# A change to a kernel

A Trainium2 kernel in raw Bass. Each change is traced through the code before it is run; then its result is given, and at the end why.

## The inputs

From the reference program:

~~~python
kernel_name = 'mk_perceiver_d1_seqx_r4_7f30c4'
~~~

The reference program's inputs, by name, type and shape:

~~~text
x: float32 [16, 64, 256]
ctx_1024: float32 [16, 1024, 256]
L0_xattn_cos: float32 [1024, 32]
L0_xattn_sin: float32 [1024, 32]
L0_xattn_ln_lat_g: float32 [256]
L0_xattn_ln_lat_b: float32 [256]
L0_xattn_ln_ctx_g: float32 [256]
L0_xattn_ln_ctx_b: float32 [256]
L0_xattn_Wq: float32 [256, 1024]
L0_xattn_Wkv: float32 [256, 2048]
L0_xattn_Wo: float32 [1024, 256]
L0_xattn_bo: float32 [256]
L0_attn_Wqkv: float32 [768, 256]
L0_attn_bqkv: float32 [768]
L0_attn_Wout: float32 [256, 256]
L0_attn_bout: float32 [256]
L0_attn_proj: float32 [16, 16, 64]
L0_ffn_Wg: float32 [256, 8]
L0_ffn_W1: float32 [8, 256, 1024]
L0_ffn_b1: float32 [8, 1024]
L0_ffn_W2: float32 [8, 1024, 256]
L0_ffn_b2: float32 [8, 256]
~~~

## The kernel

This version passes the check below. Parts that the changes do not touch are left out, as marked.

~~~python
from contextlib import ExitStack
import numpy as np
import concourse.bass as bass
from concourse import mybir
F32 = mybir.dt.float32
F32R = mybir.dt.float32r
U32 = mybir.dt.uint32
I32 = mybir.dt.int32
ALU = mybir.AluOpType
ACT = mybir.ActivationFunctionType
P = 128
B, N, D = 16, 64, 256
S = 1024
H, DH = 16, 64
HALF = DH // 2
INNER = H * DH
KC = D // P
PAIRS = H // 2
ST = S // P
TOK = B * N
TT = TOK // P
STEPS = B * PAIRS
TILES = B * ST
EPS = 1e-5
# ... lines 25 to 27 left out
F = 1024
FT = F // P
E = 8
TOPK = 2
ROWS = P
GROUPS = (TOPK * TOK + E * (ROWS - 1)) // ROWS
GT = GROUPS + 1
AH, AD, AM = 16, 16, 64
CH = TOK // 2
APAIRS = AH // 2
WB, XB = 3, 3
def build(nc, x, ctx_1024, cos, sin, lat_g, lat_b, ctx_g, ctx_b, Wq, Wkv, Wo, bo, Wqkv, bqkv, Wout, bout, proj,
          Wg, W1, b1, W2, b2, out):
    with ExitStack() as ctx:
        def sem(name):
            return ctx.enter_context(nc.semaphore(name))
        def sb(name, shape, dt=F32, scope=ctx):
            return scope.enter_context(nc.sbuf_tensor(name, shape, dt))
        ident = sb("ident", [P, P])
        consts = sb("consts", [P, 8])
        vecs = sb("vecs", [P, 4, KC])
        bias = sb("bias", [P, 2, PAIRS])
        bst = sb("bst", [P, 2, 6])
        mv = sb("mv", [P, 2, 2])
        ve = sb("ve", [P, 2])
# ... lines 53 to 63 stand in the diff
        wv = sb("wv", [P, KC, INNER], F32, xattn)
        ctab = sb("ctab", [P, S], F32, xattn)
        stab = sb("stab", [P, S], F32, xattn)
        qs = sb("qs", [P, 2, PAIRS, N], F32, xattn)
# ... lines 68 to 89 left out
        pr = sb("pr", [P, S], F32, xattn)
# ... lines 91 to 142 stand in the diff
        top = sb("top", [P, TT, 8], F32, lin)
# ... lines 144 to 158 left out
        group_r = sb("group_r", [P, GT], F32, lin)
        group_at = sb("group_at", [P, GT], I32, lin)
        group_cmp = sb("group_cmp", [P, GT, E], F32, lin)
        group_f = sb("group_f", [P, GT], F32, lin)
# ... lines 163 to 168 stand in the diff
        flat = bank[:].rearrange("p a b -> p (a b)")
        psK, psS = flat[:, 0:1024], flat[:, 1024:2048]
        psZ, psT, psZT, psO = bank[:, 4], bank[:, 5], bank[:, 6], bank[:, 7]
        heads = bank[:, 2:4].rearrange("p h (t n) -> p h t n", n=N)
# ... lines 173 to 179 stand in the diff
        fill_done, fill_st, scattered, prefix_done, rank_ps, count_done, slot_done, group_done, chosen = (
            sem(n) for n in ("fill_done", "fill_st", "scattered", "prefix_done", "rank_ps", "count_done", "slot_done", "group_done", "chosen"))
        slot_step, total_ps = sem("slot_step"), sem("total_ps")
        no_done = sem("no_done")
        lin_consts, feat_w_zero, mask_done = sem("lin_consts"), sem("feat_w_zero"), sem("mask_done")
        vbd_zero, vbd_ones = sem("vbd_zero"), sem("vbd_ones")
        lw_ps, lw_done, vec2_ps, vec2_done = sem("lw_ps"), sem("lw_done"), sem("vec2_ps"), sem("vec2_done")
        l_bn, l_stats, l_var, l_rstd, xn_done = ([sem(f"{n}{c}") for c in range(2)] for n in ("l_bn", "l_stats", "l_var", "l_rstd", "xn_done"))
        xnT_ps, xnT_done, v_ps, v_done, qk_ps, qk_done = (sem(n) for n in ("xnT_ps", "xnT_done", "v_ps", "v_done", "qk_ps", "qk_done"))
        f_ps, f_done, am_ps, am_done, c_ps, rec_done, att_done = (sem(n) for n in ("f_ps", "f_done", "am_ps", "am_done", "c_ps", "rec_done", "att_done"))
        b1_done = sem("b1_done")
        den_done, attT_ps, attT_done, w_ps, x1b_done, x2_done = (sem(n) for n in ("den_done", "attT_ps", "attT_done", "w_ps", "x1b_done", "x2_done"))
        xfT_ps, xfT_done, logit_ps, logit_done = (sem(n) for n in ("xfT_ps", "xfT_done", "logit_ps", "logit_done"))
# ... lines 193 to 205 left out
        xT_ps, ct_hi_done, ct_lo_done, x_hi_done, x_lo_done = sem("xT_ps"), sem("ct_hi_done"), sem("ct_lo_done"), sem("x_hi_done"), sem("x_lo_done")
        k_ps, kw_done, ku_done, kr_done = sem("k_ps"), sem("kw_done"), sem("ku_done"), sem("kr_done")
        sw_ld = [sem(f"sw_ld{i}") for i in range(2)]
        qs_done = sem("qs_done")
        s_ps, exp_done, clamp_done, p_hi_done, p_lo_done = sem("s_ps"), sem("exp_done"), sem("clamp_done"), sem("p_hi_done"), sem("p_lo_done")
        z_ps, rz_done, zn_done, zt_ps, zts_done, o_ps, o_done = (sem(n) for n in ("z_ps", "rz_done", "zn_done", "zt_ps", "zts_done", "o_ps", "o_done"))
        y_ps, y_done, out_st, bo_ld, x2_ld, xbo_done = (sem(n) for n in ("y_ps", "y_done", "out_st", "bo_ld", "x2_ld", "xbo_done"))
# ... lines 213 to 215 left out
        def there(j):
            return 0 <= j < STEPS
        def expert_of(eng, g):
# ... lines 219 to 226 stand in the diff
        @block.sync
        def _(sp):
            def ctx_rows(b):
                return ctx_1024[b].rearrange("(p t) d -> p t d", t=ST)
            sp.dma_start(cs_raw[:, 0], cos.rearrange("(p t) i -> p t i", t=ST)).then_inc(cs_ld, 16)
# ... lines 232 to 236 left out
            sp.dma_start(wk_raw[:], kv[:, :, 0:INNER]).then_inc(wk_ld, 16)
# ... lines 238 to 248 stand in the diff
                    wait(sp, kw_done, j + 3)
                    for r in range(4):
                        to, of = r * HALF, (r ^ 1) * HALF
                        sp.dma_start(ksw[to:to + HALF, i], kw[of:of + HALF, i]).then_inc(sw_ld[i], 16)
                if j >= 0 and there(j):
                    o = j % 2 * N
                    sp.dma_start(x_slots[j * N:(j + 1) * N, :], fill[o:o + N, :]).then_inc(fill_st, 16)
                if j % PAIRS == 1 and there(j + 15):
                    p, n = j // PAIRS % 2, j // PAIRS + 2
                    wait(sp, xT_ps, ST * (n - 1))
                    wait(sp, x_lo_done, ST * (n - 1))
# ... lines 260 to 287 stand in the diff
                sp.wait_ge(x2_done, t + 1)
# ... lines 289 to 304 stand in the diff
            sp.wait_ge(group_done, 1)
# ... lines 306 to 308 left out
            sp.wait_ge(scattered, 16 * TOPK * TT)
# ... lines 310 to 325 left out
        def _(pool):
            pool.memset(ident[:], 1.0).then_inc(ident_done, 1)
            pool.wait_ge(ident_done, 1)
            pool.affine_select(out=ident[:], in_=ident[:], compare_op=ALU.is_equal, fill=0.0, base=0,
                               pattern=[[-1, P]], channel_multiplier=1).then_inc(ident_done, 1)
# ... lines 331 to 345 left out
            def step(j):
                if there(j + 1):
                    i = (j + 1) % 2
                    wait(pool, ku_done, j + 2)
                    wait(pool, clamp_done, j + 1)
                    pool.wait_ge(sw_ld[i], ((j + 1) // 2 + 1) * 64)
                    pool.tensor_tensor(kr[:, i], kr[:, i], ksw[:, i], ALU.add).then_inc(kr_done, 1)
                if there(j + 7):
                    b, t = place(j + 7)
                    wait(pool, x_hi_done, j + 8)
                    pool.tensor_tensor(x_lo[:, b, t], raw[:, b, t], x_hi[:, b, t, 0:D].bitcast(F32), ALU.subtract).then_inc(x_lo_done, 1)
                if there(j + 12):
                    i = (j + 12) % 2
                    wait(pool, stats_done, j + 13)
# ... lines 360 to 390 stand in the diff
                pool.wait_ge(l_var[c], t + 1)
# ... lines 392 to 398 stand in the diff
                if t == 0:
                    pool.wait_ge(fill_st, 16 * (STEPS + 1))
# ... lines 401 to 413 stand in the diff
            for g in range(GROUPS):
# ... lines 415 to 420 left out
        def _(act):
# ... lines 422 to 436 left out
            def step(j):
# ... lines 438 to 478 left out
            step(-3)
            step(-2)
            queries(PAIRS - 1)
            act.wait_ge(bias_ps, 2)
# ... lines 483 to 500 stand in the diff
                for r in range(4):
                    last = act.activation(qkT[:, t % 2, r], bank[:, 7, r * P:(r + 1) * P], ACT.Identity, bias=vecs2[:, E * FT + r:E * FT + r + 1])
                last.then_inc(qk_done, 1)
# ... lines 504 to 507 left out
            def attention_turned(t):
                act.wait_ge(attT_ps, t + 1)
                act.copy(attT[:, t % 2].rearrange("p b c -> p (b c)"), bank[:, 5, 0:D]).then_inc(attT_done, 1)
            def input_turned(t):
                act.wait_ge(xfT_ps, t + 1)
                act.copy(xfT[:, t % 2], bank[:, 5, 0:D]).then_inc(xfT_done, 1)
# ... lines 514 to 533 stand in the diff
                e = expert_of(act, g)
                act.copy(b1_now[:, g % 2], vecs2[:, bass.ds(e * FT, FT)]).then_inc(b1_done, 1)
            act.wait_ge(group_done, 1)
            bias_of(0)
            for g in range(GROUPS):
                if g + 1 < GROUPS:
                    if g >= 1:
                        act.wait_ge(relu_done, FT * g)
# ... lines 542 to 544 left out
                    act.wait_ge(e_ps, g - 1)
# ... lines 546 to 552 stand in the diff
            for c, v in ((2, -0.5), (3, EPS)):
# ... lines 554 to 583 left out
            def step(j):
# ... lines 585 to 640 left out
            step(-2)
            half_queries(PAIRS - 1)
            dve.wait_ge(q_act, PAIRS)
            dve.wait_ge(q_dve, PAIRS)
# ... lines 645 to 657 stand in the diff
                dve.bn_aggr(mom[:, c, t], st6[:, c, t]).then_inc(l_stats[c], 1)
            def normalise(c, t):
                dve.wait_ge(l_rstd[c], t + 1)
                dve.wait_ge(l_stats[c], t + 1)
                if c == 0 and t >= 2:
                    dve.wait_ge(xnT_ps, t - 1)
                for to in (xn_all[:, 0, t, 0:D], xn_all[:, 1, t, 0:D]) if c else (xn[:, t % 2],):
                    dve.tensor_scalar(to, raw[:, 0, t], mom[:, c, t, 0:1], rsd[:, c, t:t + 1], ALU.subtract, ALU.mult).then_inc(xn_done[c], 1)
            def projected(t):
                dve.wait_ge(y_ps, t + 1)
                dve.tensor_tensor(raw[:, 0, t], y_bank(t), raw[:, 0, t], ALU.add).then_inc(y_done, 1)
                dve.wait_ge(y_done, t + 1)
# ... lines 670 to 676 stand in the diff
                    rows, at = slice(b * N, (b + 1) * N), b * (AD + 1)
                    last = dve.tensor_tensor(vbd[rows, t % 2, :, at:at + AD], bank[rows, 6, 0:D].rearrange("p (h d) -> p h d", h=AH),
                                             v_bias[rows, :].rearrange("p (h d) -> p h d", h=AH), ALU.add)
                last.then_inc(v_done, 1)
            def masked(t):
                dve.wait_ge(am_ps, t + 1)
                for h in range(2):
                    dve.tensor_tensor(am[:, t % 2, h], bank[:, h].rearrange("p (g c) -> p g c", g=APAIRS),
                                      mask[:].unsqueeze(1).to_broadcast([P, APAIRS, N]), ALU.mult).then_inc(am_done, 1)
# ... lines 686 to 703 left out
            def gating(t):
# ... lines 705 to 729 left out
            def slots(t):
                if t < TT - 1:
                    gates(t)
                dve.wait_ge(rank_ps, t + 1)
                dve.tensor_tensor(of_slot[:, t], bank[:, 7, 0:E], slot_0[:], ALU.add).then_inc(slot_step, 1)
                dve.wait_ge(slot_step, 3 * t + 1)
                dve.tensor_tensor(slot_of[:, t], pick[:, :, t], of_slot[:, t].unsqueeze(1).to_broadcast([P, TOPK, E]), ALU.mult).then_inc(slot_step, 1)
                dve.wait_ge(slot_step, 3 * t + 2)
                dve.tensor_reduce(slot_f[:, :, t], slot_of[:, t], mybir.AxisListType.X, ALU.add).then_inc(slot_step, 1)
# ... lines 739 to 744 stand in the diff
                dve.wait_ge(mask_done, 4)
                dve.wait_ge(lin_consts, 1)
                dve.tensor_tensor(upto[:], iota[:, 0:E].unsqueeze(2).to_broadcast([P, E, E]), iota[:, 0:E].unsqueeze(1).to_broadcast([P, E, E]),
# ... lines 748 to 778 stand in the diff
            n = TOK // ROWS
            dve.tensor_tensor(n_over[:], rows_of.unsqueeze(2).to_broadcast([P, E, n]), group_steps[:].unsqueeze(1).to_broadcast([P, E, n]),
# ... lines 781 to 811 left out
            def rows_turned(g):
                dve.wait_ge(xs_ps, g + 1)
                dve.tensor_copy(xsT[:, g % 2], bank[:, 6 + g % 2, 0:D].rearrange("p (k c) -> p k c", k=KC)).then_inc(xsT_done, 1)
            def numbers_of(g):
                if g >= 2:
# ... lines 817 to 822 stand in the diff
                dve.wait_ge(gb2_done, g + 1)
                dve.wait_ge(e_ps, g + 1)
                dve.scalar_tensor_tensor(out=ys[:, g % 2], in0=bank[:, 4 + g % 2, 0:D], scalar=xs[:, g % XB, D + 1:D + 2], in1=gb2[:, g % 2],
                                         op0=ALU.mult, op1=ALU.add).then_inc(ys_done, 1)
# ... lines 827 to 834 left out
        def _(pe):
# ... lines 836 to 856 left out
            def step(j):
                if there(j):
# ... lines 859 to 863 left out
                    for t in range(ST):
                        for c in range(2):
                            at = t * P + c * N
# ... lines 867 to 944 left out
            step(-2)
            queries(PAIRS - 1)
            pe.wait_ge(wv_ld, 16)
            pe.wait_ge(bias_done, 1)
# ... lines 949 to 1011 stand in the diff
                pe.wait_ge(qk_done, t + 1)
# ... lines 1013 to 1026 left out
            def weighted(t):
                w = 2 * (AD + 1)
                pe.wait_ge(v_done, t + 1)
                pe.wait_ge(am_done, 2 * (t + 1))
                for g in range(APAIRS):
                    for h in range(2):
                        last = pe.matmul(bank[h * N:(h + 1) * N, 2, g * w:(g + 1) * w], am[:, t % 2, h, g], vbd[:, t % 2, 2 * g + h], start=True, stop=True)
                last.then_inc(c_ps, 1)
            def turn_att(t):
                pe.wait_ge(att_done, t + 1)
                for b in range(2):
                    last = pe.transpose(bank[:, 5, b * P:(b + 1) * P], att[:, t % 2, b], ident[:])
                last.then_inc(attT_ps, 1)
            def project(t):
                pe.wait_ge(attT_done, t + 1)
# ... lines 1042 to 1048 stand in the diff
                last.then_inc(w_ps, 1)
            def turn_input(t):
                pe.wait_ge(xn_done[1], 2 * t + 1)
                for k in range(KC):
                    last = pe.transpose(bank[:, 5, k * P:(k + 1) * P], xn_all[:, 0, t, k * P:(k + 1) * P], ident[:])
# ... lines 1054 to 1095 stand in the diff
            def rows_turned(g):
                pe.wait_ge(xs_ld[g % XB], 16 * (g // XB + 1))
# ... lines 1098 to 1106 left out
            for g in range(GROUPS):
                e = expert_of(pe, g)
                pe.wait_ge(w1_ld[g % WB], 16 * (g // WB + 1))
                pe.wait_ge(xsT_done, g + 1)
                for f in range(FT):
# ... lines 1112 to 1118 stand in the diff
                if g + 1 < GROUPS:
                    rows_turned(g + 1)
                if g >= 2:
# ... lines 1122 to 1128 stand in the diff
        'L0_xattn_ln_ctx_b', 'L0_xattn_Wq', 'L0_xattn_Wkv', 'L0_xattn_Wo', 'L0_xattn_bo', 'L0_attn_Wqkv', 'L0_attn_bqkv',
# ... lines 1130 to 1149 left out
~~~

## The check

Each version is built for the chip and then run in the instruction-level simulator with its race detector on. The run must end, and the outputs must be finite and agree with the reference within bounds. A version can fail by a data race, a semaphore race, a deadlock, NaN or inf, wrong values, a read of memory that it has not written, or a refusal by the build. The simulator fills memory that was never written with NaN and refuses most reads of bytes that still belong to an earlier tile.

## Change 1, to the kernel above

~~~diff
--- before.py
+++ after.py
@@ -53,11 +53,21 @@
         rstd = sb("rstd", [P, 2])
         rz = sb("rz", [P, 2])
         raw = sb("raw", [P, 2, ST, D])
-        wo = sb("wo", [P, PAIRS, D])
         fill = sb("fill", [P, D + 2])
         wout_raw = sb("wout_raw", [P, KC, D])
         vec_rows2 = sb("vec_rows2", [E * FT + 4, P])
         vecs2 = sb("vecs2", [P, E * FT + 4])
+        feat_w = sb("feat_w", [P, 2, P])
+        vbd = sb("vbd", [P, 2, AH, 2 * (AD + 1)])
+        v_bias = sb("v_bias", [P, D])
+        mask = sb("mask", [P, N])
+        square = sb("square", [P, P])
+        ones = sb("ones", [P, P])
+        iota = sb("iota", [P, GT])
+        before = sb("before", [P, TT + 1, E])
+        numbers = sb("numbers", [P, 1])
+        wg = sb("wg", [P, KC, E])
+        cvec = sb("cvec", [P, 2])
         xattn = ctx.enter_context(ExitStack())
         wk_hi = sb("wk_hi", [P, KC, INNER], F32R, xattn)
         wk_lo = sb("wk_lo", [P, KC, INNER], F32R, xattn)
@@ -91,52 +101,33 @@
         p_hi = sb("p_hi", [P, 2, S], F32R, xattn)
         p_lo = sb("p_lo", [P, 2, S], F32R, xattn)
         xl = raw[:, 1]
-        bo_all = raw[:, 1, 0]
         qo = sb("qo", [P, PAIRS, TOK], F32, xattn)
         xattn.close()
-        wqkv_raw = raw[:, 1, 1:7]
+        wqkv_raw = raw[:, 1, 0:6]
         lin = ctx.enter_context(ExitStack())
-        with ExitStack() as attn:
-            wqkvT = sb("wqkvT", [P, KC, 3 * D], F32, attn)
-            woutT = sb("woutT", [P, 2, D], F32, attn)
-            xn = sb("xn", [P, 2, D], F32, attn)
-            xnT = sb("xnT", [P, 2, KC, P], F32, attn)
-            att = sb("att", [P, 2, 2, P], F32, attn)
-            st6 = sb("st6", [P, 2, TT, 6], F32, attn)
-            mom = sb("mom", [P, 2, TT, 2], F32, attn)
-            vpe = sb("vpe", [P, 2, TT], F32, attn)
-            rsd = sb("rsd", [P, 2, TT], F32, attn)
-            cvec = sb("cvec", [P, 2], F32, attn)
-            rec = sb("rec", [P, 2, 2, APAIRS, 2], F32, attn)
-            xn_all = sb("xn_all", [P, TOPK, TT, D + 2], F32, attn)
-            sb("apart", [P, P], F32, attn)
-            feat_w = sb("feat_w", [P, 2, P], F32, attn)
-            mask = sb("mask", [P, N], F32, attn)
-            vbd = sb("vbd", [P, 2, AH, 2 * (AD + 1)], F32, attn)
-            qkT = sb("qkT", [P, 2, 4, P], F32, attn)
-            feat_q = sb("feat_q", [P, 2, 4, 2, P], F32, attn)
-            feat_k = sb("feat_k", [P, 2, 4, 2, P], F32, attn)
-            am = sb("am", [P, 2, 2, APAIRS, N], F32, attn)
-            attT = sb("attT", [P, 2, 2, P], F32, attn)
-            xfT = sb("xfT", [P, 2, D], F32, attn)
-            v_bias = sb("v_bias", [P, D], F32, attn)
-            bout_all = sb("bout_all", [P, D], F32, attn)
-        xs = sb("xs", [P, XB, D + 2], F32, lin)
+        xn = sb("xn", [P, 2, D], F32, lin)
+        xnT = sb("xnT", [P, 2, KC, P], F32, lin)
+        att = sb("att", [P, 2, 2, P], F32, lin)
+        attT = sb("attT", [P, 2, 2, P], F32, lin)
+        xfT = sb("xfT", [P, 2, D], F32, lin)
+        qkT = sb("qkT", [P, 2, 4, P], F32, lin)
+        st6 = sb("st6", [P, 2, TT, 6], F32, lin)
+        mom = sb("mom", [P, 2, TT, 2], F32, lin)
+        vpe = sb("vpe", [P, 2, TT], F32, lin)
+        rsd = sb("rsd", [P, 2, TT], F32, lin)
+        rec = sb("rec", [P, 2, 2, APAIRS, 2], F32, lin)
+        xn_all = sb("xn_all", [P, TOPK, TT, D + 2], F32, lin)
+        sb("low", [P, 256], F32, lin)
+        bo_all = sb("bo_all", [P, D], F32, lin)
+        bout_all = sb("bout_all", [P, D], F32, lin)
         xsT = sb("xsT", [P, 2, KC, ROWS], F32, lin)
-        gb2 = sb("gb2", [P, 2, D], F32, lin)
-        ys = sb("ys", [P, 2, D], F32, lin)
-        hT = sb("hT", [P, 2, FT, ROWS], F32, lin)
-        sb("below", [P, 15 * D], F32, lin)
-        w1 = sb("w1", [P, WB, KC, F], F32, lin)
-        sb("above", [P, 16 * D], F32, lin)
-        square = sb("square", [P, P], F32, lin)
-        ones = sb("ones", [P, P], F32, lin)
-        iota = sb("iota", [P, GT], F32, lin)
-        before = sb("before", [P, TT + 1, E], F32, lin)
-        numbers = sb("numbers", [P, 1], F32, lin)
+        wqkvT = sb("wqkvT", [P, KC, 3 * D], F32, lin)
+        woutT = sb("woutT", [P, 2, D], F32, lin)
+        feat_q = sb("feat_q", [P, 2, 4, 2, P], F32, lin)
+        wo = sb("wo", [P, PAIRS, D], F32, lin)
+        feat_k = sb("feat_k", [P, 2, 4, 2, P], F32, lin)
+        am = sb("am", [P, 2, 2, APAIRS, N], F32, lin)
         b1_now = sb("b1_now", [P, 2, FT], F32, lin)
-        wg = sb("wg", [P, KC, E], F32, lin)
-        b2_all = sb("b2_all", [P, E, D], F32, lin)
         upto = sb("upto", [P, E, E], F32, lin)
         group_steps = sb("group_steps", [P, TOK // ROWS], F32, lin)
         logit = sb("logit", [P, TT, E], F32, lin)
@@ -163,6 +154,12 @@
         group_expert = sb("group_expert", [P, GT], I32, lin)
         result_no = sb("result_no", [P, 2], U32, lin)
         w2_all = sb("w2_all", [P, E, FT, D], F32, lin)
+        b2_all = sb("b2_all", [P, E, D], F32, lin)
+        w1_two = sb("w1_two", [P, WB - 1, KC, F], F32, lin)
+        w1 = [w1_two[:, 0], w1_two[:, 1], wo[:].rearrange("p (k a) d -> p k (a d)", k=KC)]
+        xs = sb("xs", [P, XB, D + 2], F32, lin)
+        gb2 = sb("gb2", [P, 2, D], F32, lin)
+        ys = sb("ys", [P, 2, D], F32, lin)
         x_slots = nc.dram_tensor("x_slots", [E * TOK + ROWS, D + 2], F32, kind="Internal").ap()
         acc = nc.dram_tensor("acc", [TOK + ROWS, D], F32, kind="Internal").ap()
         bank = ctx.enter_context(nc.psum_tensor("bank", [P, 8, 512], F32))
@@ -173,7 +170,7 @@
         pr_by_head = pr[:].rearrange("p (t h n) -> p h t n", h=2, n=N)
         x_ld, wq_ld, wk_ld, wv_ld, wo_ld, cs_ld, vec_ld = (sem(n) for n in ("x_ld", "wq_ld", "wk_ld", "wv_ld", "wo_ld", "cs_ld", "vec_ld"))
         ctx_ld = [sem(f"ctx_ld{i}") for i in range(2)]
-        vec2_ld, lw_ld, misc_ld, proj_ld = (sem(n) for n in ("vec2_ld", "lw_ld", "misc_ld", "proj_ld"))
+        vec2_ld, wout_ld, wqkv_ld, misc_ld, b2_ld, proj_ld = (sem(n) for n in ("vec2_ld", "wout_ld", "wqkv_ld", "misc_ld", "b2_ld", "proj_ld"))
         w1_ld = [sem(f"w1_ld{i}") for i in range(WB)]
         xs_ld = [sem(f"xs_ld{i}") for i in range(XB)]
         w2_ld, acc_st, ys_st = sem("w2_ld"), sem("acc_st"), sem("ys_st")
@@ -219,8 +216,10 @@
             return eng.value_load(group_expert[0:1, g:g + 1], min_val=0, max_val=E - 1)
         def place(j):
             return (j // PAIRS) % 2, j % PAIRS
+        def hT(g, f):
+            return raw[:, 1, g % 2 * 4 + f // 2, f % 2 * ROWS:(f % 2 + 1) * ROWS]
         def y_bank(t):
-            return bank[:, 4 if t else 2, 0:D]
+            return bank[:, (2, 3)[t] if t < 2 else 4, 0:D]
         def q_bank(g, c):
             return bank[:, 6 + c if g == PAIRS - 1 else 2 - 2 * (g % 2) + c, :]
         block = ctx.enter_context(nc.Block())
@@ -238,11 +237,22 @@
             sp.dma_start(raw[:, 0], ctx_rows(0)).then_inc(ctx_ld[0], 16)
             sp.dma_start(wq_raw[:], Wq.rearrange("(k p) n -> p k n", p=P)).then_inc(wq_ld, 16)
             sp.dma_start(wv[:], kv[:, :, INNER:2 * INNER]).then_inc(wv_ld, 16)
-            sp.dma_start(wo[:], Wo.rearrange("(g p) n -> p g n", p=P)).then_inc(wo_ld, 16)
             sp.wait_ge(latT_ps, TT)
             sp.dma_start(raw[:, 1], ctx_rows(1)).then_inc(ctx_ld[1], 16)
             sp.wait_ge(fill_done, 2)
             sp.dma_start(x_slots[E * TOK:, :], fill[:]).then_inc(fill_st, 16)
+            for r in range(KC):
+                for h in range(2):
+                    sp.dma_start(wout_raw[:, r, h * P:(h + 1) * P].rearrange("p (g d) -> p g d", d=AD),
+                                 Wout[r * P:(r + 1) * P, :].rearrange("p (g h d) -> p h g d", h=2, d=AD)[:, h]).then_inc(wout_ld, 16)
+            sp.dma_start(vec_rows2[0:E * FT, :], b1.rearrange("e (f p) -> (e f) p", p=P)).then_inc(vec2_ld, 16)
+            sp.dma_start(vec_rows2[E * FT:, :], bqkv[0:2 * D].rearrange("(r p) -> r p", p=P)).then_inc(vec2_ld, 16)
+            sp.dma_start(v_bias[:], bqkv[2 * D:3 * D].partition_broadcast(P)).then_inc(misc_ld, 16)
+            sp.dma_start(wg[:], Wg.rearrange("(k p) e -> p k e", p=P)).then_inc(misc_ld, 16)
+            sp.wait_ge(feat_w_zero, 1)
+            for h in range(AH):
+                r = h % 8 * AD
+                sp.dma_start(feat_w[r:r + AD, h // 8, h % 2 * AM:(h % 2 + 1) * AM], proj[h]).then_inc(proj_ld, 16)
             def step(j):
                 if there(j + 2):
                     i = j % 2
@@ -260,28 +270,23 @@
                     sp.dma_start(raw[:, p], ctx_rows(n)).then_inc(ctx_ld[p], 16)
             for j in range(-2, 0):
                 step(j)
-            for j in range(STEPS + 3):
+            for j in range(STEPS):
                 step(j)
-            sp.wait_ge(x_lo_done, TILES)
-            sp.wait_ge(xT_ps, TILES)
-            sp.dma_start(bo_all, bo.partition_broadcast(P)).then_inc(bo_ld, 16)
-            sp.dma_start(raw[:, 0], x.rearrange("b n d -> (b n) d").rearrange("(t p) d -> p t d", p=P)).then_inc(x2_ld, 16)
-            sp.dma_start(wqkv_raw, Wqkv.rearrange("(r p) c -> p r c", p=P)).then_inc(lw_ld, 16)
-            for r in range(KC):
-                for h in range(2):
-                    sp.dma_start(wout_raw[:, r, h * P:(h + 1) * P].rearrange("p (g d) -> p g d", d=AD),
-                                 Wout[r * P:(r + 1) * P, :].rearrange("p (g h d) -> p h g d", h=2, d=AD)[:, h]).then_inc(lw_ld, 16)
-            sp.dma_start(vec_rows2[0:E * FT, :], b1.rearrange("e (f p) -> (e f) p", p=P)).then_inc(vec2_ld, 16)
-            sp.dma_start(vec_rows2[E * FT:, :], bqkv[0:2 * D].rearrange("(r p) -> r p", p=P)).then_inc(vec2_ld, 16)
-            sp.wait_ge(feat_w_zero, 1)
-            for h in range(AH):
-                r = h % 8 * AD
-                sp.dma_start(feat_w[r:r + AD, h // 8, h % 2 * AM:(h % 2 + 1) * AM], proj[h]).then_inc(proj_ld, 16)
+                if j == STEPS - 14:
+                    sp.wait_ge(x_lo_done, TILES - ST)
+                    sp.wait_ge(xT_ps, TILES - ST)
+                    sp.dma_start(raw[:, 0], x.rearrange("b n d -> (b n) d").rearrange("(t p) d -> p t d", p=P)).then_inc(x2_ld, 16)
+                if j == STEPS - 10:
+                    sp.wait_ge(k_ps, STEPS - PAIRS)
+                    sp.dma_start(wo[:], Wo.rearrange("(g p) n -> p g n", p=P)).then_inc(wo_ld, 16)
+                if j == STEPS - 7:
+                    sp.wait_ge(x_lo_done, TILES)
+                    sp.wait_ge(xT_ps, TILES)
+                    sp.wait_ge(s_ps, STEPS - PAIRS)
+                    sp.dma_start(bo_all[:], bo.partition_broadcast(P)).then_inc(bo_ld, 16)
+                    sp.dma_start(bout_all[:], bout.partition_broadcast(P)).then_inc(bo_ld, 16)
+                    sp.dma_start(wqkv_raw, Wqkv.rearrange("(r p) c -> p r c", p=P)).then_inc(wqkv_ld, 16)
             sp.wait_ge(o_ps, STEPS)
-            sp.dma_start(v_bias[:], bqkv[2 * D:3 * D].partition_broadcast(P)).then_inc(misc_ld, 16)
-            sp.dma_start(bout_all[:], bout.partition_broadcast(P)).then_inc(misc_ld, 16)
-            sp.dma_start(wg[:], Wg.rearrange("(k p) e -> p k e", p=P)).then_inc(misc_ld, 16)
-            sp.dma_start(b2_all[:], b2.partition_broadcast(P)).then_inc(misc_ld, 16)
             def second_weights(e):
                 sp.dma_start(w2_all[:, e:e + 2], W2[e:e + 2].rearrange("e (f p) d -> p e f d", p=P)).then_inc(w2_ld, 16)
             def accumulate_from(t):
@@ -289,16 +294,15 @@
                 sp.dma_start(acc[t * P:(t + 1) * P, :], raw[:, 0, t]).then_inc(acc_st, 16)
                 if t == 0:
                     sp.dma_start(acc[TOK:, :], raw[:, 0, t]).then_inc(acc_st, 16)
-            for e in range(0, E - 2, 2):
+            sp.dma_start(b2_all[:], b2.partition_broadcast(P)).then_inc(b2_ld, 16)
+            for e in range(0, E, 2):
                 second_weights(e)
-            for t in range(TT - 1):
+            for t in range(TT):
                 accumulate_from(t)
             sp.wait_ge(y_ps, TT)
-            second_weights(E - 2)
-            accumulate_from(TT - 1)
             def first_weights(g):
                 e = expert_of(sp, g)
-                sp.dma_start(w1[:, g % WB], W1[bass.ds(e, 1)].rearrange("o (k p) f -> p (o k) f", p=P)).then_inc(w1_ld[g % WB], 16)
+                sp.dma_start(w1[g % WB], W1[bass.ds(e, 1)].rearrange("o (k p) f -> p (o k) f", p=P)).then_inc(w1_ld[g % WB], 16)
             def rows_in(g):
                 at = sp.value_load(group_at[0:1, g:g + 1], min_val=0, max_val=E * TOK)
                 sp.dma_start(xs[:, g % XB], x_slots[bass.ds(at, ROWS), :]).then_inc(xs_ld[g % XB], 16)
@@ -360,31 +364,30 @@
                     pool.tensor_tensor(ve[:, i:i + 1], mv[:, i, 1:2], consts[:, 3:4], ALU.add).then_inc(var_done, 1)
                     wait(pool, var_done, j + 13)
                     pool.tensor_tensor(rstd[:, i:i + 1], ve[:, i:i + 1], consts[:, 2:3], ALU.pow).then_inc(rstd_done, 1)
+            def constants():
+                pool.memset(feat_w[:], 0.0).then_inc(feat_w_zero, 1)
+                pool.memset(cvec[:, 0:1], -0.5)
+                pool.memset(cvec[:, 1:2], EPS)
+                pool.memset(vbd[:], 0.0).then_inc(vbd_zero, 1)
+                pool.wait_ge(vbd_zero, 1)
+                for b in range(2):
+                    at = b * (AD + 1) + AD
+                    pool.memset(vbd[b * N:(b + 1) * N, :, :, at:at + 1], 1.0).then_inc(vbd_ones, 1)
+                    pool.wait_ge(vbd_ones, b + 1)
+                pool.memset(square[:], 1.0).then_inc(mask_done, 1)
+                pool.iota(numbers[:], [[1, 1]], base=0, channel_multiplier=1, allow_small_or_imprecise_dtypes=True)
+                pool.iota(iota[:], [[1, GT]], base=0, channel_multiplier=0, allow_small_or_imprecise_dtypes=True)
+                pool.memset(ones[:], 1.0)
+                pool.memset(before[:, 0], 0.0).then_inc(lin_consts, 1)
+                pool.wait_ge(mask_done, 1)
+                pool.affine_select(out=square[:], in_=square[:], compare_op=ALU.is_ge, fill=0.0, base=0,
+                                   pattern=[[1, P]], channel_multiplier=-1).then_inc(mask_done, 1)
             for j in range(-12, 0):
                 step(j)
-            for j in range(STEPS + 3):
+                if j == -4:
+                    constants()
+            for j in range(STEPS):
                 step(j)
-            pool.wait_ge(s_ps, STEPS)
-            pool.wait_ge(ku_done, STEPS)
-            pool.memset(feat_w[:], 0.0).then_inc(feat_w_zero, 1)
-            pool.memset(cvec[:, 0:1], -0.5)
-            pool.memset(cvec[:, 1:2], EPS)
-            pool.memset(vbd[:], 0.0).then_inc(vbd_zero, 1)
-            pool.wait_ge(vbd_zero, 1)
-            for b in range(2):
-                at = b * (AD + 1) + AD
-                pool.memset(vbd[b * N:(b + 1) * N, :, :, at:at + 1], 1.0).then_inc(vbd_ones, 1)
-                pool.wait_ge(vbd_ones, b + 1)
-            pool.wait_ge(o_ps, STEPS)
-            pool.memset(square[:], 1.0).then_inc(mask_done, 1)
-            pool.iota(numbers[:], [[1, 1]], base=0, channel_multiplier=1, allow_small_or_imprecise_dtypes=True)
-            pool.iota(iota[:], [[1, GT]], base=0, channel_multiplier=0, allow_small_or_imprecise_dtypes=True)
-            pool.memset(ones[:], 1.0)
-            pool.memset(before[:, 0], 0.0).then_inc(lin_consts, 1)
-            pool.wait_ge(mask_done, 1)
-            pool.affine_select(out=square[:], in_=square[:], compare_op=ALU.is_ge, fill=0.0, base=0,
-                               pattern=[[1, P]], channel_multiplier=-1).then_inc(mask_done, 1)
-            pool.wait_ge(vbd_ones, 2)
             def moment_scale(c, t):
                 pool.wait_ge(l_stats[c], t + 1)
                 pool.tensor_tensor(vpe[:, c, t:t + 1], mom[:, c, t, 1:2], cvec[:, 1:2], ALU.add).then_inc(l_var[c], 1)
@@ -392,7 +395,7 @@
                 pool.tensor_tensor(rsd[:, c, t:t + 1], vpe[:, c, t:t + 1], cvec[:, 0:1], ALU.pow).then_inc(l_rstd[c], 1)
             def output_bias(t):
                 if t == 0:
-                    pool.wait_ge(misc_ld, 64)
+                    pool.wait_ge(bo_ld, 32)
                 pool.wait_ge(xn_done[0], t + 1)
                 pool.tensor_tensor(raw[:, 0, t], raw[:, 0, t], bout_all[:], ALU.add).then_inc(x1b_done, 1)
             def scatter(t):
@@ -401,13 +404,16 @@
                 pool.wait_ge(slot_done, t + 1)
                 for k in range(TOPK):
                     pool.indirect_dma_start(x_slots, bass.IndirectOffsetOnAxis(ap=slot[:, k, t:t + 1], axis=0), xn_all[:, k, t], None).then_inc(scattered, 16)
-            for s in range(-1, TT + 2):
+            moment_scale(0, 0)
+            output_bias(0)
+            moment_scale(0, 1)
+            for s in range(TT + 3):
+                if 0 <= s - 3:
+                    scatter(s - 3)
                 if 0 <= s - 1 < TT:
                     moment_scale(1, s - 1)
-                if s + 1 < TT:
-                    moment_scale(0, s + 1)
-                if s >= 2:
-                    scatter(s - 2)
+                if s + 2 < TT:
+                    moment_scale(0, s + 2)
                 if s + 1 < TT:
                     output_bias(s + 1)
             pool.wait_ge(acc_st, 16 * (TT + 1))
@@ -483,18 +489,24 @@
             for k in range(KC):
                 act.activation(wv[:, k], wv[:, k], ACT.Identity, scale=vecs[:, 2, k:k + 1]).then_inc(wv_done, 1)
             step(-1)
-            def weights_turned(r):
-                act.wait_ge(lw_ps, r + 1)
-                w, c = (wqkvT, r) if r < 6 else (woutT, r - 6)
-                act.copy(w[:, :, c * P:(c + 1) * P], bank[:, r % 2, 0:D].rearrange("p (k c) -> p k c", k=KC)).then_inc(lw_done, 1)
+            def weights_turned(n):
+                act.wait_ge(lw_ps, n + 1)
+                w, c = (woutT, n) if n < 2 else (wqkvT, n - 2)
+                act.copy(w[:, :, c * P:(c + 1) * P], psT[:, 0:D].rearrange("p (k c) -> p k c", k=KC)).then_inc(lw_done, 1)
+            def turned(t):
+                act.wait_ge(xnT_ps, t + 1)
+                act.copy(xnT[:, t % 2].rearrange("p k c -> p (k c)"), bank[:, 5, 0:D]).then_inc(xnT_done, 1)
             for j in range(STEPS + 3):
                 step(j)
-                if j in (STEPS - 2, STEPS - 1):
-                    for r in range(4):
-                        weights_turned((j - STEPS + 2) * 4 + r)
-                if j == STEPS - 1:
+                if j == STEPS - 10:
                     act.wait_ge(vec2_ps, 1)
-                    act.copy(vecs2[:], bank[:, 0, 0:E * FT + 4]).then_inc(vec2_done, 1)
+                    act.copy(vecs2[:], psT[:, 0:E * FT + 4]).then_inc(vec2_done, 1)
+                if j in (STEPS - 9, STEPS - 8):
+                    weights_turned(j - STEPS + 9)
+                if STEPS - 5 <= j <= STEPS:
+                    weights_turned(j - STEPS + 7)
+                if j == STEPS + 1:
+                    turned(0)
             act.wait_ge(vec2_done, 1)
             def keys_queries(t):
                 act.wait_ge(qk_ps, t + 1)
@@ -514,20 +526,17 @@
             def gap_turned(t):
                 act.wait_ge(gap_done, t + 1)
                 act.activation(gate[:, 1, t:t + 1], gate[:, 0, t:t + 1], ACT.Exp).then_inc(gap_exp, 1)
-            def turned(t):
-                act.wait_ge(xnT_ps, t + 1)
-                act.copy(xnT[:, t % 2].rearrange("p k c -> p (k c)"), bank[:, 5, 0:D]).then_inc(xnT_done, 1)
-            for s in range(-1, TT + 2):
-                if 0 <= s < TT:
+            for s in range(TT + 3):
+                if s < TT:
                     keys_queries(s)
-                if s >= 2:
-                    gap_turned(s - 2)
+                if 0 <= s - 3:
+                    gap_turned(s - 3)
                 if 0 <= s - 1 < TT:
                     attention_turned(s - 1)
-                if 0 <= s < TT:
+                if s < TT:
                     features(s)
-                if 0 <= s - 1 < TT:
-                    input_turned(s - 1)
+                if 0 <= s - 2 < TT:
+                    input_turned(s - 2)
                 if s + 1 < TT:
                     turned(s + 1)
             def bias_of(g):
@@ -546,7 +555,7 @@
                 for f in range(FT):
                     if f % 2 == 0:
                         act.wait_ge(h_ps, FT // 2 * g + f // 2 + 1)
-                    act.activation(hT[:, g % 2, f], bank[:, f // 2, f % 2 * ROWS:(f % 2 + 1) * ROWS], ACT.Relu,
+                    act.activation(hT(g, f), bank[:, f // 2, f % 2 * ROWS:(f % 2 + 1) * ROWS], ACT.Relu,
                                    bias=b1_now[:, g % 2, f:f + 1]).then_inc(relu_done, 1)
         @block.vector
         def _(dve):
@@ -645,13 +654,6 @@
             queries(0)
             step(-1)
             biases(1)
-            for j in range(STEPS + 3):
-                step(j)
-                if j == STEPS - 1:
-                    dve.wait_ge(bo_ld, 16)
-                    dve.wait_ge(x2_ld, 16)
-                    dve.tensor_tensor(raw[:, 0], raw[:, 0], bo_all.unsqueeze(1).to_broadcast([P, TT, D]), ALU.add).then_inc(xbo_done, 1)
-            dve.wait_ge(xbo_done, 1)
             def moments(c, t):
                 dve.bn_stats(st6[:, c, t], raw[:, 0, t]).then_inc(l_bn[c], 1)
                 dve.wait_ge(l_bn[c], t + 1)
@@ -670,7 +672,7 @@
                 moments(0, t)
             def values(t):
                 if t == 0:
-                    dve.wait_ge(misc_ld, 64)
+                    dve.wait_ge(misc_ld, 32)
                     dve.wait_ge(vbd_ones, 2)
                 dve.wait_ge(v_ps, t + 1)
                 for b in range(2):
@@ -739,6 +741,7 @@
                 dve.wait_ge(slot_step, 3 * t + 3)
                 dve.tensor_copy(slot[:, :, t], slot_f[:, :, t]).then_inc(slot_done, 1)
             def constants():
+                dve.wait_ge(o_ps, STEPS)
                 dve.wait_ge(mask_done, 2)
                 for h in range(2):
                     dve.tensor_copy(mask[h * N:(h + 1) * N, :], square[h * N:(h + 1) * N, h * N:(h + 1) * N]).then_inc(mask_done, 1)
@@ -748,31 +751,41 @@
                                   ALU.is_ge).then_inc(upto_done, 1)
                 dve.tensor_scalar(slot_0[:], iota[:, 0:E], float(TOK), -1.0, ALU.mult, ALU.add)
                 dve.tensor_scalar(group_steps[:], iota[:, 0:TOK // ROWS], float(ROWS), None, ALU.mult)
-                dve.wait_ge(o_ps, STEPS)
                 for k in range(TOPK):
                     dve.scalar_tensor_tensor(out=xn_all[:, k, :, D], in0=iota[:, 0:TT], scalar=float(P), in1=numbers[:].to_broadcast([P, TT]),
                                              op0=ALU.mult, op1=ALU.add)
-            for s in range(-1, TT + 1):
-                if 0 <= s - 1:
+            for j in range(STEPS):
+                step(j)
+                if STEPS - 5 <= j <= STEPS - 2:
+                    dve.wait_ge(bo_ld, 32)
+                    dve.wait_ge(x2_ld, 16)
+                    for t in range(2 * (j - STEPS + 5), 2 * (j - STEPS + 6)):
+                        dve.tensor_tensor(raw[:, 0, t], raw[:, 0, t], bo_all[:], ALU.add).then_inc(xbo_done, 1)
+            dve.wait_ge(xbo_done, TT)
+            projected(0)
+            normalise(0, 0)
+            step(STEPS)
+            projected(1)
+            constants()
+            for s in range(TT + 3):
+                if 0 <= s - 1 < TT:
                     result(s - 1)
-                if 0 <= s < TT:
+                if 0 <= s - 3:
+                    gating(s - 3)
+                if s < TT:
                     values(s)
-                if s >= 2:
-                    slots(s - 2)
-                if 0 <= s - 1:
+                if 0 <= s - 3 < TT - 1:
+                    slots(s - 3)
+                if 0 <= s - 1 < TT:
                     residual(s - 1)
                 if s + 1 < TT:
-                    projected(s + 1)
-                if 0 <= s - 1:
+                    normalise(0, s + 1)
+                if s < TT:
+                    masked(s)
+                if 0 <= s - 1 < TT:
                     normalise(1, s - 1)
-                if 0 <= s < TT:
-                    masked(s)
-                if s + 1 < TT:
-                    normalise(0, s + 1)
-                if 0 <= s - 1:
-                    gating(s - 1)
-                if s == -1:
-                    constants()
+                if s + 2 < TT:
+                    projected(s + 2)
             dve.wait_ge(top_done, 3 * TT)
             dve.wait_ge(total_ps, 1)
             rows_of = bank[:, 3, 0:E]
@@ -817,6 +830,8 @@
                     dve.wait_ge(ys_st, 16 * (g - 1))
                 dve.tensor_copy(result_no[:, g % 2:g % 2 + 1], xs[:, g % XB, D:D + 1]).then_inc(no_done, 1)
             def second_bias(g):
+                if g == 0:
+                    dve.wait_ge(b2_ld, 16)
                 e = expert_of(dve, g)
                 dve.tensor_scalar(gb2[:, g % 2], b2_all[:, bass.ds(e, 1)].rearrange("p o d -> p (o d)"), xs[:, g % XB, D + 1:D + 2], None, ALU.mult).then_inc(gb2_done, 1)
             def weighted_rows(g):
@@ -949,63 +964,73 @@
             for g in range(PAIRS):
                 biases(1, g)
             step(-1)
-            def weights_turned(r):
-                if r >= 2:
-                    pe.wait_ge(lw_done, r - 1)
+            def weights_turned(n):
+                if n:
+                    pe.wait_ge(lw_done, n)
+                if n == 0:
+                    pe.wait_ge(vec2_done, 1)
+                    pe.wait_ge(wout_ld, 64)
+                if n == 2:
+                    pe.wait_ge(wqkv_ld, 16)
                 for k in range(KC):
-                    w, c = (wqkv_raw, r) if r < 6 else (wout_raw, r - 6)
-                    last = pe.transpose(bank[:, r % 2, k * P:(k + 1) * P], w[:, c, k * P:(k + 1) * P], ident[:])
+                    w, c = (wout_raw, n) if n < 2 else (wqkv_raw, n - 2)
+                    last = pe.transpose(psT[:, k * P:(k + 1) * P], w[:, c, k * P:(k + 1) * P], ident[:])
                 last.then_inc(lw_ps, 1)
-            def project_heads(t, half):
-                if t == 0 and half == 0:
+            def project_heads(t, first, end):
+                if first == 0 and t == 0:
                     pe.wait_ge(exp_done, STEPS)
                     pe.wait_ge(wo_ld, 16)
-                if t >= 2 and half == 0:
+                if first == 0 and t >= 3:
                     pe.wait_ge(y_done, t)
-                for g in range(4 * half, 4 * half + 4):
+                for g in range(first, end):
                     last = pe.matmul(y_bank(t), qo[:, g, t * P:(t + 1) * P], wo[:, g], start=(g == 0), stop=(g == PAIRS - 1))
-                if half:
+                if end == PAIRS:
                     last.then_inc(y_ps, 1)
-            for j in range(STEPS + 3):
-                step(j)
-                if j == STEPS - 2:
-                    pe.wait_ge(ku_done, STEPS)
-                    pe.wait_ge(lw_ld, 80)
-                if j in (STEPS - 2, STEPS - 1):
-                    for r in range(4):
-                        weights_turned((j - STEPS + 2) * 4 + r)
-                if j == STEPS - 1:
-                    pe.wait_ge(vec2_ld, 32)
-                    pe.wait_ge(lw_done, 7)
-                    pe.transpose(bank[:, 0, 0:E * FT + 4], vec_rows2[:], ident[0:E * FT + 4, 0:E * FT + 4]).then_inc(vec2_ps, 1)
-                if j == STEPS:
-                    project_heads(0, 0)
-                    project_heads(0, 1)
             def turn(t):
                 pe.wait_ge(xn_done[0], t + 1)
+                if t == 0:
+                    pe.wait_ge(lw_done, 8)
                 for k in range(KC):
                     last = pe.transpose(bank[:, 5, k * P:(k + 1) * P], xn[:, t % 2, k * P:(k + 1) * P], ident[:])
                 last.then_inc(xnT_ps, 1)
+            for j in range(STEPS + 3):
+                step(j)
+                if j == STEPS - 10:
+                    pe.wait_ge(ct_lo_done, TILES)
+                    pe.wait_ge(vec2_ld, 32)
+                    pe.transpose(psT[:, 0:E * FT + 4], vec_rows2[:], ident[0:E * FT + 4, 0:E * FT + 4]).then_inc(vec2_ps, 1)
+                if j in (STEPS - 9, STEPS - 8):
+                    weights_turned(j - STEPS + 9)
+                if STEPS - 5 <= j <= STEPS:
+                    weights_turned(j - STEPS + 7)
+                if j in (STEPS - 1, STEPS):
+                    project_heads(j - STEPS + 1, 0, PAIRS)
+                if j == STEPS:
+                    turn(0)
             def keys_queries(t):
                 pe.wait_ge(xnT_done, t + 1)
                 if t == 0:
                     pe.wait_ge(o_done, STEPS)
-                if t >= 3:
-                    pe.wait_ge(slot_step, 3 * (t - 3) + 1)
+                if t >= 4:
+                    pe.wait_ge(slot_step, 3 * (t - 4) + 1)
                 for r in range(4):
                     for k in range(KC):
                         last = pe.matmul(bank[:, 7, r * P:(r + 1) * P], wqkvT[:, k, r * P:(r + 1) * P], xnT[:, t % 2, k], start=(k == 0), stop=(k == KC - 1))
                 last.then_inc(qk_ps, 1)
             def values(t):
+                if t == 1:
+                    pe.wait_ge(v_done, 1)
                 if t >= 2:
-                    pe.wait_ge(logit_done, t - 1)
+                    pe.wait_ge(x2_done, t - 1)
+                if t >= 3:
+                    pe.wait_ge(logit_done, t - 2)
                 for k in range(KC):
                     last = pe.matmul(bank[:, 6, 0:D], xnT[:, t % 2, k], wqkvT[:, k, 2 * D:3 * D], start=(k == 0), stop=(k == KC - 1))
                 last.then_inc(v_ps, 1)
             def features(t):
                 if t == 0:
                     pe.wait_ge(vec2_done, 1)
-                    pe.wait_ge(y_done, 1)
+                    pe.wait_ge(y_done, 2)
                     pe.wait_ge(proj_ld, 16 * AH)
                 else:
                     pe.wait_ge(att_done, t)
@@ -1042,7 +1067,7 @@
                 if t < TT - 1:
                     pe.wait_ge(v_done, t + 2)
                 else:
-                    pe.wait_ge(logit_done, t)
+                    pe.wait_ge(logit_done, t - 1)
                 for h in range(2):
                     for b in range(2):
                         last = pe.matmul(bank[b * N:(b + 1) * N, 6, 0:D], attT[:, t % 2, b, h * N:(h + 1) * N], woutT[:, h], start=(h == 0), stop=(h == 1))
@@ -1054,42 +1079,50 @@
                 last.then_inc(xfT_ps, 1)
             def logits(t):
                 pe.wait_ge(xfT_done, t + 1)
+                if t < TT - 1:
+                    pe.wait_ge(x2_done, t + 2)
+                else:
+                    pe.wait_ge(logit_done, t)
                 for k in range(KC):
                     last = pe.matmul(bank[:, 6, 0:E], xfT[:, t % 2, k * P:(k + 1) * P], wg[:, k], start=(k == 0), stop=(k == KC - 1))
                 last.then_inc(logit_ps, 1)
             def rank(t):
                 pe.wait_ge(chosen, t + 1)
+                if t + 3 < TT:
+                    pe.wait_ge(qk_done, t + 4)
                 if t:
                     pe.wait_ge(prefix_done, t)
                     pe.wait_ge(slot_step, 3 * (t - 1) + 1)
                 pe.matmul(bank[:, 7, 0:E], square[:], picked[:, t], start=True, stop=False, skip_group_check=True)
                 pe.matmul(bank[:, 7, 0:E], ones[:], before[:, t], start=False, stop=True, skip_group_check=True).then_inc(rank_ps, 1)
-            for s in range(-1, TT + 1):
-                if 0 <= s < TT:
+            for s in range(TT + 2):
+                if s < TT:
                     keys_queries(s)
                     values(s)
-                if 0 <= s - 1:
+                if 0 <= s - 1 < TT:
                     turn_att(s - 1)
-                if 0 <= s and s + 1 < TT:
-                    project_heads(s + 1, 0)
-                if 0 <= s < TT:
+                if s + 2 < TT:
+                    project_heads(s + 2, 0, 4)
+                if 0 <= s - 3:
+                    rank(s - 3)
+                if s < TT:
                     features(s)
-                if s >= 2:
-                    rank(s - 2)
-                if 0 <= s - 1:
+                if 0 <= s - 1 < TT:
                     project(s - 1)
-                if 0 <= s and s + 1 < TT:
-                    project_heads(s + 1, 1)
-                if 0 <= s < TT:
+                if s + 2 < TT:
+                    project_heads(s + 2, 4, 6)
+                if 0 <= s - 2 < TT:
+                    turn_input(s - 2)
+                if s < TT:
                     products(s)
-                if 0 <= s - 1:
-                    turn_input(s - 1)
-                if 0 <= s < TT:
-                    weighted(s)
-                if 0 <= s - 1:
-                    logits(s - 1)
+                if s + 2 < TT:
+                    project_heads(s + 2, 6, PAIRS)
+                if 0 <= s - 2 < TT:
+                    logits(s - 2)
                 if s + 1 < TT:
                     turn(s + 1)
+                if s < TT:
+                    weighted(s)
             pe.wait_ge(prefix_done, TT)
             pe.matmul(bank[:, 3, 0:E], ones[:], before[:, TT], start=True, stop=True).then_inc(total_ps, 1)
             rank(TT - 1)
@@ -1112,7 +1145,7 @@
                     if g and f % 2 == 0:
                         pe.wait_ge(relu_done, FT * (g - 1) + f + 2)
                     for k in range(KC):
-                        last = pe.matmul(bank[:, f // 2, f % 2 * ROWS:(f % 2 + 1) * ROWS], w1[:, g % WB, k, f * P:(f + 1) * P], xsT[:, g % 2, k],
+                        last = pe.matmul(bank[:, f // 2, f % 2 * ROWS:(f % 2 + 1) * ROWS], w1[g % WB][:, k, f * P:(f + 1) * P], xsT[:, g % 2, k],
                                          start=(k == 0), stop=(k == KC - 1))
                     if f % 2 == 1:
                         last.then_inc(h_ps, 1)
@@ -1122,7 +1155,7 @@
                     pe.wait_ge(ys_done, g - 1)
                 for f in range(FT):
                     pe.wait_ge(relu_done, FT * g + f + 1)
-                    last = pe.matmul(bank[:, 4 + g % 2, 0:D], hT[:, g % 2, f], w2_all[:, bass.ds(e, 1), f].rearrange("p o d -> p (o d)"),
+                    last = pe.matmul(bank[:, 4 + g % 2, 0:D], hT(g, f), w2_all[:, bass.ds(e, 1), f].rearrange("p o d -> p (o d)"),
                                      start=(f == 0), stop=(f == FT - 1))
                 last.then_inc(e_ps, 1)
 _INS = ['x', 'ctx_1024', 'L0_xattn_cos', 'L0_xattn_sin', 'L0_xattn_ln_lat_g', 'L0_xattn_ln_lat_b', 'L0_xattn_ln_ctx_g',
~~~

### Trace

1. Hunks in order.
 - Allocations: `wo` leaves the persistent scope. `feat_w`, `vbd`, `v_bias`, `mask`, `square`, `ones`, `iota`, `before`, `numbers`, `wg` and `cvec` enter it.
 - `bo_all` becomes its own tile and `wqkv_raw` becomes `raw[:, 1, 0:6]`. The `attn` sub-scope disappears and `lin` is one flat list. `b2_all`, `w1_two`, `xs`, `gb2` and `ys` now follow `w2_all`.
 - Semaphores: `lw_ld` splits into `wout_ld` and `wqkv_ld`; `b2_ld` is new.
 - `hT` becomes a view of `raw[:, 1]`; `y_bank` uses banks 2, 3, then 4.
 - SP: early loads, loads at j = 114, 118 and 121, then `b2_all` and all of W2 after `o_ps`.
 - Pool: constants at j = -4.
 - ACT and PE: weight transposes through `psT` (bank 5).
 - DVE: bias adds at j = 123..126.
 - The final pipeline becomes one stage deeper on four engines.

2. Early constants. SP waits for `feat_w_zero` before its step loop. Pool increments it in `constants()` after `step(-4)`. Pool's `sw_ld` wait needs `there(j + 1)`, so it first occurs at j = -1. The context loads Pool needs were issued above SP's wait, so no cycle appears here.

3. Load of `x` into `raw[:, 0]` at j = 114. It waits for `x_lo_done` and `xT_ps` at 120. Batch 14 is the last even batch and ends at tile 120, and the last refill (j = 105, n = 15) goes to slot 1. Pool reaches count 120 in its step 112, which needs swaps only for 113, and SP is past those. Closed by the two 120 waits.

4. `bo_all` and `bout_all` at j = 121. Offsets from the start of `lin`, in bytes: `xn`, `xnT`, `att`, `attT`, `xfT` reach 10240; `qkT` 14336; `st6`, `mom`, `vpe`, `rsd`, `rec` 15232; `xn_all` 31744; `low` 32768; the two bias tiles 34816. In `xattn`, `wk_hi`, `wk_lo`, `wv`, `ctab`, `stab` also reach 32768, then comes `qs`, 2048 bytes per slot. The bias tiles lie exactly on `qs` slot 0, which fits batch 14 there and `s_ps` at 120. The match also confirms that `lin` starts where `xattn` started.

5. `wo` at 53248..61440 and `woutT` at 43008..45056 lie on tiles in lines left out, so their ordering at j = 118..120 cannot be judged. The waits `k_ps` at 120 and `ct_lo_done` at 128 are what is printed.

6. PSUM. `project_heads(0)` at PE's j = 127 writes bank 2 after `exp_done` reaches 128. t = 1 uses bank 3. t = 2 uses bank 4 after `keys_queries(0)` waited for `o_done`. From t = 3 there is a `y_done` wait. `features(0)` waits for `y_done` at 2 before the low banks are reused. Bank 5 turns alternate through `lw_ps`/`lw_done`, and `turn(0)` waits for `lw_done` at 8. These hold.

7. Late loads: the block used to put W2's last quarter behind `sp.wait_ge(y_ps, TT)`. Now `sp.dma_start(b2_all[:], ...)` and all four `second_weights` follow only `sp.wait_ge(o_ps, STEPS)`. Which `xattn` tile can lie underneath? `qo` is the last tile of `xattn`, 8*1024*4 = 32768 bytes. `project_heads` reads it as `qo[:, g, t * P:(t + 1) * P]` until `y_ps` reaches 8. Does either load touch it?

8. Place of `b2_all`. Continuing step 4: `xsT` 36864, `wqkvT` 43008, `woutT` 45056, `feat_q` 53248, `wo` 61440, `feat_k` 69632, `am` 77824, `b1_now` 77888. Then small tiles of total S. Printed ones alone: `upto` 256, `group_steps` 32, `logit` 256, `top` 256, `group_r` 96, `group_at` 96, `group_cmp` 768, `group_f` 96, `group_expert` 96, `result_no` 8, so S is at least 1960. `w2_all` (65536) ends at 143424 + S and `b2_all` (8192) at 151616 + S, so at 153576 or more.

9. Highest possible start of `qo`. Persistent tiles: small ones from `ident` to `rz` 728, `raw` 16384, `fill` 1032, `wout_raw` 2048, `vec_rows2` 512, `vecs2` 272, sum 20976. New: 1024 + 4352 + 1024 + 256 + 512 + 512 + 96 + 288 + 4 + 64 + 8 = 8140. Base 29116. The Trainium skill's SBUF page gives about 208 KiB usable per partition, 224 less 16 of DMA scratch, or 212992 bytes. Then `qo` must start no higher than 212992 - 29116 - 32768 = 151108 above the base. `b2_all` ends at least 2468 bytes beyond that.

10. Cross-check with the earlier layout. There `w2_all` ended at about 149,100 + S and only its last quarter, beginning at about 132,700 + S, waited for `y_ps`. That is the pattern of a tail lying over `qo`, which puts `qo` between those figures. Since 151616 + S exceeds that end, `b2_all` would lie over `qo` under that reading too. `w2_all` now ends about 5,600 lower and may or may not clear it. Padding of `numbers` or `cvec` would only raise the base and lower the limit.

11. Is there another order? `b2_all` is issued once `o_ps` reaches 128. `qo` is read by PE with g = 0 first for every t: `project_heads(0, 0, PAIRS)` at j = 127 through `project_heads(7, ...)` at s = 5, long after `o_ps`. Neither `b2_ld` nor any printed wait links those reads to the DMA. The `y_ps` wait comes after it in SP's stream and guards only W1. The DMA writes all 128 partitions.

12. Remaining places. `w1[2]` views `wo` and loads after `y_ps`. `hT` on `raw[:, 1]` is written in the expert phase, after `wqkv_raw` was turned (`lw_done` at 8). `b2_ld` at 16 precedes `second_bias(0)`. `bo_ld` at 32 and `misc_ld` at 32 each match two DMAs, `wout_ld` at 64 matches four. Pool's scatter covers t = 0..7.

13. Weighing. The handshakes and PSUM reuse hold where printed. The fault is the early `b2_all` load: by the byte sum it lands on the front of `qo` while PE still reads it, with nothing ordering the two. The sum rests on the 208 KiB figure and a last-in placement of `qo`. The forecast is a race between the `b2_all` DMA and the projection's use of `qo`.

Verdict before the run: it fails with a data race (chance of passing: 36 in 100).

### Result

The version failed with a data race.

~~~text
RaceCondition: Single-core race (core 0)
READ(qo) without proper synchronization with prior op WRITE(b2_all) that updates b2_ld to 16, but this READ only waited on b2_ld >= 0. The prior op is SDMA packets on HWDGE queue of SP (qSPDynamicHW) engines 0,1,2,3,4,5,6,7,8,9,10,11,12,13,14,15 (#696 on engine 0).
Prior Instruction I-914 :  SP DMACopy wait:S[o_ps]>=128 out=[dt.float32@b2_all_set:[[2048, 128], [1, 2048]]] in=[dt.float32@in_L0_ffn_b2_dram_set:[[0, 128], [1, 2048]]] queue=qSPDynamicHW mode=Copy oob_is_err=True cce_op=AluOpType.bypass single_packet=False ant_dge_precooked=True  update:S[b2_ld]+=16
Current Instruction I-21371 :  PE Matmult out=[dt.float32@bank_set+2048:[[4096, 128], [1, 256]]] in=[dt.float32@wo_set:[[2048, 128], [1, 256]], dt.float32@qo_set+256:[[8192, 128], [1, 128]]] start_tensor_calc=True stop_tensor_calc=False tile_size=(128, 128) tile_position=(0, 0) 
~~~

## Trying a fix

Step 11 found this fault. I-914 is the `b2_all` load, released by `o_ps` at 128; I-21371 is the PE read at `qo_set+256`, g = 0 and t = 2, waiting on no `b2_ld`. The load needs `y_ps` at 8 first, which SP already awaits.

~~~diff
--- before.py
+++ after.py
@@ -295,5 +295,4 @@
                 if t == 0:
                     sp.dma_start(acc[TOK:, :], raw[:, 0, t]).then_inc(acc_st, 16)
-            sp.dma_start(b2_all[:], b2.partition_broadcast(P)).then_inc(b2_ld, 16)
             for e in range(0, E, 2):
                 second_weights(e)
@@ -301,4 +300,5 @@
                 accumulate_from(t)
             sp.wait_ge(y_ps, TT)
+            sp.dma_start(b2_all[:], b2.partition_broadcast(P)).then_inc(b2_ld, 16)
             def first_weights(g):
                 e = expert_of(sp, g)
~~~

`y_ps` reaches 8 on the last projection matmul, after every `qo` read, and needs no `b2_all`, so no cycle appears; `second_bias(0)` still waits for `b2_ld`. `w2_all` ends where `b2_all` starts, which the message puts below byte 1536 of `qo`, so its early tail could meet t = 2 only in a narrow band. A fault later in the deeper pipeline could have been hidden. A pass is likely. Chance of passing: 88 in 100.

The patched version passed the check.

The run confirms that the patched version passes, though it was not run on a chip. The patch cures the fault. It gives up the overlap of the `b2_all` load with the `accumulate_from` calls: the load now also follows their last `x2_done` wait, which is more order than `y_ps` alone. The pass leaves open whether `w2_all` ends before `qo` or only below the bytes still read unordered.

## Why change 1 failed

The deciding rule is that a tile which reuses bytes may be written only after the old tile's last use of those bytes. `y_ps` counts the reads of `qo`; `o_ps` does not. Before the change, `b2_all` stood ahead of the small tiles and `w2_all`, ending about 83,500 bytes from the start of `lin`, well below `qo`. Of the loads of W2 and `b2_all`, only W2's last quarter came after the wait for `y_ps`. The change moved `b2_all` onto `qo` and left its load behind `o_ps`.

A chip could be harmed. The Trainium skill's architecture overview calls unsynchronised concurrent access to the same memory a real hazard, and here bias rows could replace values of `qo` before PE reads them (not run).

The trace in hindsight. The verdict was right. Steps 7 to 11 decided it: the layout sum, then the missing `y_ps` wait. The sums recount: 143424 + S, 151616 + S, 29116, 151108 and 2468.

Step 11 is too wide where it puts reads from `project_heads(0, 0, PAIRS)` on "long after `o_ps`". The calls for t = 0 and 1 stand at j = 127 and 128, inside the step loop. The first unordered read reported is t = 2, so those two were likely ordered by PE's own sequence; the `o_ps` increments are left out. Its "guards only W1" is loose too: the `xs` loads of `rows_in` also come after that wait in SP's stream.

Step 9 rested on the 208 KiB figure, and step 10 on reading the earlier `y_ps` wait as a guard for `qo`; the `xattn` tiles that place `qo` are left out. The message settles the overlap with `b2_all`. The patched version's pass shows that the early `w2_all` loads race with no read of `qo`, which answers step 10's doubt as far as ordering goes but does not fix where `w2_all` ends. It also settles step 5 for the simulator.

To carry over. When a change reorders tiles in a scope that reuses another scope's bytes, add up which of the old scope's bytes each early-loaded tile covers, and check that its load is ordered after the last use of those bytes, here through `y_ps` rather than `o_ps`.
